# A change to a kernel

A Trainium2 kernel in Tile. Each change is traced through the code before it is run; then its result is given, and at the end why.

## The inputs

From the reference program:

~~~python
kernel_name = 'mk_gnn_resnorm_d4_gnn_r8_44db38'
~~~

The reference program's inputs, by name, type and shape:

~~~text
x: float32 [6250, 128]
src: int32 [100000]
dst: int32 [100000]
edge_attr_128: float32 [100000, 128]
edge_type_3: int32 [100000]
edge_weight: float32 [100000]
L0_gnn_u: float32 [64, 128]
L0_gnn_W0: float32 [128, 384]
L0_gnn_b0: float32 [128]
L0_gnn_W1: float32 [128, 128]
L0_gnn_b1: float32 [128]
L0_gnn_W2: float32 [128, 128]
L0_gnn_b2: float32 [128]
L0_gnn_g0: float32 [128]
L0_gnn_bt0: float32 [128]
L0_gnn_g1: float32 [128]
L0_gnn_bt1: float32 [128]
L0_gnn_g2: float32 [128]
L0_gnn_bt2: float32 [128]
L1_gnn_W: float32 [128, 128]
L1_gnn_b: float32 [128]
L2_gnn_Wmsg: float32 [3, 256, 128]
L2_gnn_bmsg: float32 [3, 128]
L2_gnn_Wupd: float32 [256, 128]
L2_gnn_bupd: float32 [128]
L2_gnn_gamma: float32 [128]
L2_gnn_beta: float32 [128]
L3_gnn_W: float32 [128, 128]
L3_gnn_b: float32 [128]
L3_gnn_gamma: float32 [128]
L3_gnn_beta: float32 [128]
~~~

## The kernel

This version passes the check below. Parts that the changes do not touch are left out, as marked.

~~~python
import math
from contextlib import ExitStack
import concourse.bass as bass
import concourse.tile as tile
from concourse import mybir
from concourse._compat import with_exitstack
from concourse.masks import make_identity
F32 = mybir.dt.float32
F16 = mybir.dt.float16
BF16 = mybir.dt.bfloat16
I32 = mybir.dt.int32
AF = mybir.ActivationFunctionType
OP = mybir.AluOpType
AX = mybir.AxisListType
N, E, D = 6250, 100000, 128
NW = 49
NP = NW * 128
NB = 13
CH = E // 128
ET = E - CH * 128
UN = 11
# ... lines 22 to 28 stand in the diff
TW = 640.0
SX = 1024.0
SY = 256.0
SWT = 4096.0
def quant(q, sg):
    q = min(max(q, 0.0), 1.0)
    return N * q * q + sg * 2.0 * N * q * math.sqrt(q * (1.0 - q) / E)
def window(c0, c1, sg=6.0, pad=3):
    lo = int(math.floor(quant(128.0 * c0 / E, -sg))) - pad
    hi = int(math.ceil(quant(128.0 * c1 / E, sg))) + pad + 1
    return max(lo, 0), min(hi, NP)
WIN = [window(c, c + 1) for c in range(NCH)]
WINB = [window(CB * b, CB * b + CB, 5.0) for b in range(NBD)]
def cols(bands, k):
    return min(512, WINB[bands - 1][1] - 512 * k)
def blocks(bands):
    return (WINB[bands - 1][1] + 511) // 512
def pairs(bands, k):
    hi = WINB[bands - 1][1]
    r = []
    for b in range(bands):
        x0, x1 = max(WINB[b][0], 512 * k), min(WINB[b][1], 512 * k + 512, hi)
# ... lines 51 to 56 stand in the diff
    return 128 * (r + 1) <= n - 4.5 * math.sqrt(n)
def ready_band(ratio, r):
    for b in range(NBD):
        if need(E / N * 128.0 * ratio * (b + 1) / NBD, r):
            return b
    return NBD - 1
LEVB = [ready_band(1.0, r) for r in range(NLEV)]
# ... lines 64 to 67 left out
class Gnn:
# ... lines 69 to 72 left out
    def setup(self):
        nc, tc, a = self.nc, self.tc, self.a
        c = self.const
        self.ident = c.tile([128, 128], F32, name="ident")
# ... lines 77 to 79 left out
        ws = ExitStack()
        wt = ws.enter_context(tc.tile_pool(name="wtmp", bufs=1))
        def load(name, src, shape, pool=c):
# ... lines 83 to 91 left out
        w0 = load("w0", a["L0_gnn_W0"], [128, 384], wt)
        w1 = load("w1", a["L0_gnn_W1"], [128, 128], wt)
        w2 = load("w2", a["L0_gnn_W2"], [128, 128], wt)
# ... lines 95 to 109 left out
        with tc.tile_pool(name="wps", bufs=2, space=bass.MemoryType.PSUM) as ps:
            def tr(name, src, pool=c):
# ... lines 112 to 138 left out
            nc.scalar.copy(self.b2[0:3, :], p[0:3, :])
        ws.close()
# ... lines 141 to 147 left out
    def load_x(self, pool):
        nc, a = self.nc, self.a
        self.xn = pool.tile([128, NW, 128], F32, name="xn")
# ... lines 151 to 163 stand in the diff
        for j in range(min(4, NW - 4 * b)):
            self.nc.tensor.transpose(p[:, 128 * j:128 * j + 128],
                                     col[:, 4 * b + j:4 * b + j + 1].to_broadcast([128, 128]), self.ident)
    def bn_fold(self, wk, h, g, bt):
        nc = self.nc
        s = wk.tile([128, NB, 6], F32, name="bns")
        for b in range(NB):
            nc.vector.bn_stats(s[:, b, :], h[:, 512 * b:min(N, 512 * b + 512)])
        mv = wk.tile([128, 2], F32, name="bnm")
        nc.vector.bn_aggr(mv, s)
        sc = wk.tile([128, 2], F32, name="bnc")
        nc.vector.tensor_scalar(sc[:, 0:1], mv[:, 1:2], EPS, None, op0=OP.add)
        nc.scalar.activation(sc[:, 0:1], sc[:, 0:1], AF.Sqrt)
        nc.vector.reciprocal(sc[:, 0:1], sc[:, 0:1])
        nc.vector.tensor_mul(sc[:, 0:1], sc[:, 0:1], g)
# ... lines 179 to 195 left out
    def rows_ap(self, d, b, k):
        return d[512 * b:512 * b + 128 * k].rearrange("(j p) d -> p j d", p=128)
    def stats_block(self, wk, b):
# ... lines 199 to 208 left out
        nc.vector.tensor_scalar(m[:, 0, :k], st[:, :, 6], 0.0, None, op0=OP.is_gt)
        nc.vector.tensor_scalar(m[:, 1, :k], m[:, 0, :k], -1.0, 1.0, op0=OP.mult, op1=OP.add)
# ... lines 211 to 215 left out
        nc.vector.tensor_scalar(st[:, :, 8], st[:, :, 5], 1.0 / SX, None, op0=OP.mult)
        nc.vector.tensor_scalar(st[:, :, 9], st[:, :, 5], 1.0 / SY, None, op0=OP.mult)
    def node_l0(self, vt, done, h=None):
        nc, tc = self.nc, self.tc
        with tc.tile_pool(name="n0p", bufs=2, space=bass.MemoryType.PSUM) as ps, tc.tile_pool(name="n0w", bufs=2) as wk, \
                tc.tile_pool(name="n0h", bufs=1) as hp:
# ... lines 222 to 228 stand in the diff
                nc.tensor.matmul(p[:, :w], self.w0a, xt[:, :w], start=True, stop=False)
                nc.tensor.matmul(p[:, :w], self.w0b, vt(ps, wk, b), start=False, stop=True)
# ... lines 231 to 237 stand in the diff
                bi = wk.tile([128, 1], F32, name="n0bi")
                nc.vector.tensor_add(bi, p[:, 0:1], self.l0b[l + 1])
                for b in range(NB):
# ... lines 241 to 243 left out
                    nc.tensor.matmul(p[:, :w], ws, h[:, s], start=True, stop=True)
                    nc.scalar.activation(h[:, s], p[:, :w], AF.Relu, bias=bi)
            sc = self.bn_fold(wk, h, self.l0g[2], self.l0t[2])
# ... lines 247 to 257 stand in the diff
            p = ps.tile([128, 4, 128], F32, name="fbp")
            for j in range(k):
                n0 = 512 * b + 128 * j
                nc.tensor.matmul(p[:, j, :], h[:, n0:n0 + 128], dg, start=True, stop=False)
                nc.tensor.matmul(p[:, j, :], self.ones, tr, start=False, stop=True)
            y = wk.tile([128, 4, 128], F32, name="fby")
            nc.vector.tensor_add(y[:, 0:k], p[:, 0:k], self.xn[:, 4 * b:4 * b + k, :])
            self.ln(wk, self.xn[:, 4 * b:4 * b + k, :], y, k)
            done(ps, wk, b, k)
    def node_l1(self, ps, wk, b, agg, sc):
# ... lines 268 to 275 left out
        with tc.issue_after(last.ins):
            xt = self.transpose_block(ps, wk, b)
# ... lines 278 to 286 left out
    def node_l2(self, ps, wk, b, agg, sc):
# ... lines 288 to 295 left out
        with tc.issue_after(last.ins):
            xt = self.transpose_block(ps, wk, b)
# ... lines 298 to 337 left out
    def finish_l3(self, h):
        nc, tc = self.nc, self.tc
        with tc.tile_pool(name="f3p", bufs=2, space=bass.MemoryType.PSUM) as ps, tc.tile_pool(name="f3w", bufs=2) as wk:
            sc = self.bn_fold(wk, h, self.l3g, self.l3t)
# ... lines 342 to 357 left out
    def front(self, sc):
        nc, tc, a, c = self.nc, self.tc, self.a, self.fc
        ident = self.ident
        self.idh = sc.tile([128, 128], F16, name="idh")
        nc.vector.tensor_copy(self.idh, ident)
        pi = c.tile([128, 3], I32, name="pi")
        nc.gpsimd.iota(pi[:, 0:1], pattern=[[0, 1]], base=0, channel_multiplier=1)
        nc.vector.tensor_scalar(pi[:, 1:2], pi[:, 0:1], 4, None, op0=OP.arith_shift_right)
        nc.vector.tensor_scalar(pi[:, 2:3], pi[:, 0:1], 15, None, op0=OP.bitwise_and)
        pf = c.tile([128, 3], F32, name="pf")
        nc.vector.tensor_copy(pf, pi)
        nc.vector.tensor_scalar(pf[:, 1:2], pf[:, 1:2], 1.0, None, op0=OP.add)
        nc.vector.tensor_scalar(pf[:, 2:3], pf[:, 2:3], 128.0, None, op0=OP.mult)
        self.iwp = sc.tile([128, CB // 2, NW, 2], F16, name="iwp")
        nc.gpsimd.iota(self.iwp, pattern=[[0, CB // 2], [1, NW], [0, 2]], base=0, channel_multiplier=0,
# ... lines 373 to 380 stand in the diff
        nc.vector.memset(self.sel, 0.0)
        nc.vector.memset(self.sel[:, 33:34], 1.0)
        self.ones16 = c.tile([128, 1], F16, name="ones16")
        nc.vector.memset(self.ones16, 1.0)
        self.ones32 = c.tile([128, 1], F32, name="ones32")
# ... lines 386 to 395 stand in the diff
        self.base = c.tile([NW, NBD + 1], F32, name="base")
        nc.vector.memset(self.base[:, 0:1], 0.0)
        self.cntb = c.tile([NW, NBD], F32, name="cntb")
        self.thr = c.tile([NW, NBD + 1], F32, name="thr")
        nc.sync.dma_start(self.thr, a["const"][4 * NCH:4 * NCH + NW * (NBD + 1)].rearrange("(w b) -> w b", w=NW))
        self.ws = sc.tile([128, NCH], F16, name="ws")
        self.V = sc.tile([128, NCH // 2, 2, 2], F16, name="V")
        self.VD = sc.tile([128, B1 * CB // 2, 3, 2], F16, name="VD")
# ... lines 404 to 412 stand in the diff
                                           ap=[[0, 128], [NCH, 4], [1, NCH]]))
            k1i = wk.tile([128, NBD, CB], I32, name="k1i", bufs=1)
            nc.gpsimd.iota(k1i, pattern=[[0, NBD], [8, CB]], base=0, channel_multiplier=0)
            k1 = wk.tile([128, NBD * CB], F32, name="k1", bufs=1)
            nc.vector.tensor_scalar(k1, k1i.rearrange("p a b -> p (a b)"), pf[:, 1:2], None, op0=OP.add)
# ... lines 418 to 420 left out
            for g in range(8):
                r0 = 102 * g
                R = min(102, NCH - r0)
# ... lines 424 to 438 left out
                nc.vector.tensor_scalar(f[:R, 0], f[:R, 0], float(NP - 1), None, op0=OP.min)
                nc.vector.scalar_tensor_tensor(f[:R, 5], f[:R, 2], float(NP), f[:R, 0], op0=OP.mult, op1=OP.add)
                def tr(src):
                    p = ps.tile([128, 128], F32, name="sm")
                    nc.tensor.transpose(p[:, :R], src, ident[:R, :R])
                    return p[:, :R]
                def pr(x):
                    return x.rearrange("p (c i) -> p c i", i=2)
                sl = slice(r0, r0 + R)
                Vv = self.V.rearrange("p c v i -> p v c i")[:, :, r0 // 2:(r0 + R) // 2, :]
                nc.scalar.copy(self.ws[:, sl], tr(f[:R, 3, :]))
                nc.vector.tensor_scalar(Vv[:, 1], pr(tr(f[:R, 4, :])), pf[:, 2:3], None, op0=OP.add)
                nc.vector.tensor_copy(Vv[:, 0], pr(k1[:, sl]))
                nc.vector.tensor_copy(self.six[:, sl], tr(f[:R, 0, :]))
# ... lines 453 to 458 stand in the diff
                    self.check(wk, v, 0.0, OP.is_lt)
                    self.check(wk, v, win[0:n, q, r0:r0 + r1] if n == 128 else win[0:n, q, r0 + r1 - 1:r0 + r1], OP.is_ge)
                both(self.dl[:, r0:r0 + full], 1, 128, full)
                nd = min(R, B1 * CB - r0)
                if nd > 0:
                    both(db[:, :nd], 3, 128, nd)
                if g == 7:
# ... lines 466 to 483 stand in the diff
        wsv = self.ws.rearrange("p (c i) -> p c i", i=2)
        C2 = slice(17 * b, 17 * b + 17)
        oh = w.tile([128, 17, NW, 2], F16, name="oh")
        nc.vector.tensor_tensor(oh, wsv[:, C2, None, :].to_broadcast([128, 17, NW, 2]), self.iwp, op=OP.is_equal)
        T = ps.tile([128, 512], F32, name="sm")
        for cc in range(CB):
            nc.tensor.matmul(T[0:CB, 0:NW], self.sel[:, 33 - cc:67 - cc], oh[:, cc // 2, :, cc % 2],
                             start=(cc == 0), stop=(cc == CB - 1))
        Ts = w.tile([CB, NW], F16, name="Ts")
        nc.scalar.copy(Ts, T[0:CB, 0:NW])
        cp = ps.tile([128, 512], F32, name="sm")
        nc.tensor.matmul(cp[0:CB, 0:NW], self.U[0:CB, 0:CB], Ts, start=True, stop=True)
        Cs = w.tile([CB, NW], F16, name="Cs")
        nc.scalar.copy(Cs, cp[0:CB, 0:NW])
        cn = ps.tile([128, 512], F32, name="sm")
        nc.tensor.matmul(cn[0:NW, 0:1], Ts, self.ones16[0:CB], start=True, stop=True)
        nc.vector.tensor_copy(self.cntb[:, b:b + 1], cn[0:NW, 0:1])
        nc.vector.tensor_add(self.base[:, b + 1:b + 2], self.base[:, b:b + 1], self.cntb[:, b:b + 1])
        ixf = w.tile([NW, 1], F32, name="ixf")
        nc.vector.scalar_tensor_tensor(ixf, self.base[:, b:b + 1], float(LROW - 128), self.wsb, op0=OP.min, op1=OP.add)
        ix = w.tile([NW, 1], I32, name="ix")
        nc.vector.tensor_copy(ix, ixf)
        prod = w.tile([128, 17, NW, 2], F16, name="prod", bufs=1)
        for q in range(4):
            k = min(5, 17 - 5 * q)
# ... lines 509 to 531 stand in the diff
            cl = self.cell[:, b]
# ... lines 533 to 548 stand in the diff
        nc.vector.tensor_add(L[:, 0], L[:, 0], L[:, 1])
        lp = ps.tile([128, 512], F32, name="sm")
        nc.tensor.transpose(lp[0:NW, 0:128], L[:, 0], self.ident)
# ... lines 552 to 555 left out
    def load_level(self, r, w, ps):
# ... lines 557 to 562 left out
        nc.tensor.transpose(p[:, 0:NW], lf, self.ident[0:NW, 0:NW])
        Li = w.tile([128, 3, NW], I32, name="lvL")
        nc.vector.tensor_copy(Li[:, 0], p[:, 0:NW])
        nc.vector.tensor_scalar(Li[:, 1], Li[:, 0], 7, None, op0=OP.arith_shift_right)
        nc.vector.tensor_scalar(Li[:, 2], Li[:, 0], 127, None, op0=OP.bitwise_and)
# ... lines 568 to 578 stand in the diff
            k = min(3, NW - t0)
            acc = ps.tile([128, 3, 130], F32, name="acc")
            first = True
# ... lines 582 to 596 stand in the diff
            if kk == 0:
                continue
            d = self.S[:, t0:t0 + kk, :]
            if gi == 0:
                nc.scalar.copy(d, acc[:, 0:kk, 0:129])
            else:
                nc.vector.tensor_add(d, d, acc[:, 0:kk, 0:129])
    def l0(self, h1, srt):
        nc, tc = self.nc, self.tc
        groups = [[0], [1], [2, 3], [4, 5, 6], list(range(7, NLEV))]
        with tc.tile_pool(name="gat", bufs=2) as w, tc.tile_pool(name="srp", bufs=2, space=bass.MemoryType.PSUM) as ps:
            sw = srt.enter_context(tc.tile_pool(name="srt", bufs=2, side="right"))
            nxt = 0
            for gi, rs in enumerate(groups):
# ... lines 611 to 615 left out
                lev = {r: self.load_level(r, w, ps) for r in rs}
# ... lines 617 to 620 left out
                if nxt == NBD and srt is not None:
                    srt.close()
                    srt = None
                    hp = h1.enter_context(tc.tile_pool(name="hl1p", bufs=1, side="right"))
                    self.hl1 = hp.tile([128, NW, 2, 128], F16, name="hl1")
                    self.z3 = self.hl1.rearrange("p a b c -> p (a b c)").bitcast(F32).rearrange("p (a c) -> p a c", c=128)
                    self.load_x(hp)
            self.check(w, self.cntb, 128.0, OP.is_gt)
            self.check(w, self.base[:, 1:NBD + 1], self.thr[:, 0:NBD], OP.is_lt)
            self.check(w, self.base[:, NBD:NBD + 1], self.thr[:, NBD:NBD + 1], OP.is_gt)
    def mlp(self):
        nc = self.nc
        rc = self.rc
        nc.vector.tensor_scalar(rc, self.S[:, :, 128], 1.0, None, op0=OP.max)
        nc.vector.reciprocal(rc, rc)
        def vt(ps, wk, b):
# ... lines 637 to 643 stand in the diff
            nc.vector.tensor_copy(t[:, 0:128 * k], p[:, 0:128 * k])
            return t[:, 0:128 * k]
        def done(ps, wk, b, k):
            self.store_hl(self.hl1, self.t1d, b, k)
        self.node_l0(vt, done, h=self.S.rearrange("p w d -> p (w d)"))
    def store_hl(self, hl, d, b, k):
        nc = self.nc
        x = self.xn[:, 4 * b:4 * b + k, :]
        t = hl[:, 4 * b:4 * b + k]
        nc.scalar.activation(t[:, :, 0, :], x, AF.Copy, scale=SX)
        nc.vector.scalar_tensor_tensor(t[:, :, 1, :], x, SX, t[:, :, 0, :], op0=OP.mult, op1=OP.subtract)
        if d is not None:
            nc.sync.dma_start(self.rows_ap(d, b, k), t.rearrange("p j h d -> p j (h d)"))
    def build(self):
        nc, tc = self.nc, self.tc
        wk, ps = self.bw, self.bp
        for k in range(blocks(B1)):
            specs = [("t", B1, F16, self.at[k])]
            if k < blocks(B2):
# ... lines 663 to 719 stand in the diff
        table = {1: self.t1d, 2: self.t2d, 3: self.t3d}[l]
        nbd = {1: B1, 2: B2, 3: B3}[l]
        c0 = CB * nbd
        kd = blocks(nbd)
        WG = 7
        with tc.tile_pool(name="lw", bufs=2) as wk, tc.tile_pool(name="lp", bufs=1, space=bass.MemoryType.PSUM) as ps:
# ... lines 726 to 731 left out
            tails = {b: [c for c in range(c0, NCH) if touch(c, b)] for b in range(NB)}
            acc, sta, dfin = {}, {}, set()
            def bank(b):
                if b not in acc:
                    if tails[b]:
                        acc[b] = ps.tile([128, 512], F32, name="lacc", bufs=2)
                        nc.tensor.matmul(acc[b], zero[:, 0:128], zero, start=True, stop=False, skip_group_check=True)
                    else:
                        acc[b] = ps.tile([128, 512], F32, name="lS0" if l == 2 else "ld", bufs=2 if l == 3 else 1)
# ... lines 741 to 760 left out
            def dense(b):
                n = cols(nbd, b)
                if l == 2:
                    S = [ps.tile([128, 512], F32, name=f"lS{v}", bufs=1) for v in range(3)]
                else:
                    A = bank(b)
                for w0 in range(0, NW, WG):
# ... lines 768 to 779 left out
                    for j in range(WG):
                        ws = w0 + j
# ... lines 782 to 795 left out
                if l == 2:
                    sv = []
                    for v in range(3):
                        sv.append(wk.tile([128, 512], F32, name="sv", bufs=3))
                        nc.scalar.activation(sv[v][:, 0:n], S[v][:, 0:n], AF.Copy, scale=SY / SX * (1.0 if v == 0 else 2.0 ** 24))
                    for v in range(3):
                        nc.tensor.matmul(bank(b)[:, 0:n], self.ms[:, v, :], sv[v][:, 0:n], start=(v == 0 and not tails[b]),
                                         stop=False, skip_group_check=True)
                dfin.add(b)
# ... lines 805 to 809 left out
            gen = (x for b in dorder for x in dense(b))
            done = 0
            def stat_bank(b):
# ... lines 813 to 821 stand in the diff
            for i, c in enumerate(range(c0, NCH)):
                lo, hi = WIN[c]
                if l < 3:
                    g = wk.tile([128, 256], F16, name="tg", bufs=12)
                else:
                    g = wk.tile([128, 128], F32, name="tg3", bufs=12)
# ... lines 828 to 835 stand in the diff
                    nc.vector.tensor_scalar(o[:, 0:hi - lo], self.iof[:, 0:hi - lo], self.dl[:, c:c + 1],
                                            self.wt[:, c:c + 1], op0=OP.is_equal, op1=OP.mult)
                    parts = [g]
                for b in range(lo // 512, (hi - 1) // 512 + 1):
                    x0, x1 = max(lo, 512 * b), min(hi, 512 * b + 512)
                    for part in parts:
# ... lines 842 to 848 stand in the diff
                    if tails[b][-1] <= c and (b >= kd or b in dfin):
                        fin.remove(b)
                        finish(b)
            for _ in gen:
# ... lines 853 to 856 left out
            self.finish_l3(h)
    def take_stats(self, ps, wk, b, sta):
# ... lines 859 to 872 stand in the diff
    def y_block(self, ps, wk, b):
        nc = self.nc
        k = min(4, NW - 4 * b)
        xt = self.transpose_block(ps, wk, b)
        for j in range(k):
            n0 = 512 * b + 128 * j
            p = ps.tile([128, 3, 128], F32, name="yps", bufs=1)
            nc.tensor.matmul(p, xt[:, 128 * j:128 * j + 128], self.m2, start=True, stop=True)
            t = wk.tile([128, 3, 2, 128], F16, name="yhl")
            nc.scalar.activation(t[:, :, 0, :], p, AF.Copy, scale=SY)
            nc.vector.scalar_tensor_tensor(t[:, :, 1, :], p, SY, t[:, :, 0, :], op0=OP.mult, op1=OP.subtract)
            nc.sync.dma_start(self.t2d.rearrange("(t n) d -> n t d", t=3)[n0:n0 + 128],
                              t.rearrange("p t h d -> p t (h d)"))
    def fast(self):
        nc, tc, dr = self.nc, self.tc, self.dram
        self.t1d = dr.tile([NP, 256], F16, name="t1d")
        self.t2d = dr.tile([3 * NP, 256], F16, name="t2d")
        self.t3d = dr.tile([NP, 128], F32, name="t3d")
        self.at = [dr.tile([128, NW, cols(B1, k)], F16, name=f"at{k}") for k in range(blocks(B1))]
        self.ae = [dr.tile([128, NW, cols(B2, k)], I32, name=f"ae{k}") for k in range(blocks(B2))]
        self.aw = [dr.tile([128, NW, cols(B3, k)], F32, name=f"aw{k}") for k in range(blocks(B3))]
        with tc.tile_pool(name="fc", bufs=1) as self.fc:
# ... lines 895 to 900 left out
            self.front(srt.enter_context(tc.tile_pool(name="sc", bufs=1, side="right")))
            h1 = ExitStack()
# ... lines 903 to 910 stand in the diff
                self.mlp()
                with tc.tile_pool(name="hsw", bufs=2) as wk, \
                        tc.tile_pool(name="hsp", bufs=1, space=bass.MemoryType.PSUM) as ps:
                    self.head_stats(ps, wk)
                self.build()
# ... lines 916 to 922 stand in the diff
            sq = wk.tile([128, 3, 128], F32, name="gdq")
            nc.scalar.activation(sq, self.m2, AF.Square)
# ... lines 925 to 931 left out
            nc.vector.tensor_scalar(v, s[:, 0:384], 300.0, None, op0=OP.is_gt)
# ... lines 933 to 941 left out
    def gen_agg(self, dst, M, seg, lhs, nper=1):
        nc, tc = self.nc, self.tc
        HB = 7
        with tc.tile_pool(name="gc", bufs=1) as gc, tc.tile_pool(name="gk", bufs=2) as gk, \
                tc.tile_pool(name="gp", bufs=1, space=bass.MemoryType.PSUM) as gp:
            zero = gc.tile([128, 512], F32, name="gz")
            nc.vector.memset(zero, 0.0)
            io = gc.tile([128, 512 * HB], F32, name="gio")
            for half in range(2):
# ... lines 951 to 953 left out
                nc.gpsimd.iota(io, pattern=[[1, 512 * HB]], base=n0, channel_multiplier=0,
                               allow_small_or_imprecise_dtypes=True)
                acc = gp.tile([128, HB, 512], F32, name="gacc")
                for b in range(nb):
                    nc.tensor.matmul(acc[:, b, :], zero[:, 0:128], zero, start=True, stop=False, skip_group_check=True)
                def body(e0, rows, per):
# ... lines 960 to 964 left out
                    for u in range(per):
                        l = get(u)
                        oh = gk.tile([128, 512 * HB], F32, name="goh")
# ... lines 968 to 995 left out
    def lhs_stats(self):
        nc, a = self.nc, self.a
        def f(gk, e0, rows, per):
            ty = self.ld(gk, "gty", a["edge_type_3"], e0, rows, per, I32)
# ... lines 1000 to 1032 left out
    def general(self):
# ... lines 1034 to 1037 left out
        with tc.tile_pool(name="gagg", bufs=1) as ga:
# ... lines 1039 to 1062 left out
            with tc.tile_pool(name="gnp", bufs=2, space=bass.MemoryType.PSUM) as ps, tc.tile_pool(name="gnw", bufs=2) as wk:
                for b in range(NB):
                    self.node_l1(ps, wk, b, blk(b), 5)
                    k = min(4, NW - 4 * b)
                    xt = self.transpose_block(ps, wk, b)
# ... lines 1068 to 1081 left out
            with tc.tile_pool(name="gnh", bufs=1) as hp:
                h = hp.tile([128, NP], F32, name="h3")
                with tc.tile_pool(name="gnp", bufs=2, space=bass.MemoryType.PSUM) as ps, tc.tile_pool(name="gnw", bufs=2) as wk:
                    for b in range(NB):
# ... lines 1086 to 1088 left out
                        for j in range(k):
                            nc.scalar.activation(z[:, j, :], self.xn[:, 4 * b + j, :], AF.Copy,
                                                 scale=self.st[:, 4 * b + j, 6:7])
                            nc.tensor.transpose(p[:, 128 * j:128 * j + 128], z[:, j, :], self.ident)
# ... lines 1093 to 1096 left out
    def rows_to_cols(self, agg, m, c0):
        nc = self.nc
        with self.tc.tile_pool(name="rtc", bufs=2, space=bass.MemoryType.PSUM) as ps:
            for w in range(NW):
                p = ps.tile([128, 512], F32, name="rc")
                nc.tensor.transpose(p[:, 0:m], agg[0:m, 128 * w:128 * w + 128], self.ident[0:m, 0:m])
                nc.vector.tensor_copy(self.st[:, w, c0:c0 + m], p[:, 0:m])
# ... lines 1104 to 1109 stand in the diff
        g.fast()
    if mode == "general":
        g.general()
    elif mode == "both":
        with tc.If(g.guard() > 0):
            g.general()
_INS = ['x', 'src', 'dst', 'edge_attr_128', 'edge_type_3', 'edge_weight', 'L0_gnn_u', 'L0_gnn_W0', 'L0_gnn_b0',
# ... lines 1117 to 1147 left out
~~~

## The check

Each version is built for the chip and then run in the instruction-level simulator with its race detector on. The run must end, and the outputs must be finite and agree with the reference within bounds. A version can fail by a data race, a semaphore race, a deadlock, NaN or inf, wrong values, a read of memory that it has not written, or a refusal by the build. The simulator fills memory that was never written with NaN and refuses most reads of bytes that still belong to an earlier tile. Tile gives a tile its slot at its first write; tiles of one tag take their slots in the order in which the code first writes them, while other ready work may be reordered; a deadlock over slots is found when the kernel is built.

## Change 1, to the kernel above

~~~diff
--- before.py
+++ after.py
@@ -22,7 +22,7 @@
 EPS = 1e-5
 NBD, CB, NCH = 23, 34, 782
 LROW = 2304
-NG = 16
+NG = 10
 NLEV = 17
 NST = 10
 B1, B2, B3 = 18, 14, 15
@@ -51,6 +51,7 @@
         if x0 < x1:
             r.append((b, x0, x1))
     return r
+RC = max(sum(x1 - x0 for _, x0, x1 in pairs(B1, k)) for k in range(blocks(B1)))
 def touch(c, b):
     return WIN[c][0] < min(512 * b + 512, NP) and WIN[c][1] > 512 * b
 def need(n, r):
@@ -151,13 +152,13 @@
         nc.vector.memset(self.xn[:, NW - 1, :], 0.0)
         nc.scalar.dma_start(self.xn[:, 0:NW - 1, :], a["x"][0:128 * (NW - 1)].rearrange("(w p) d -> p w d", p=128))
         nc.scalar.dma_start(self.xn[0:N - 128 * (NW - 1), NW - 1, :], a["x"][128 * (NW - 1):N])
-    def transpose_block(self, ps, wk, b):
+    def transpose_block(self, ps, wk, b, bufs=2):
         nc = self.nc
         k = min(4, NW - 4 * b)
         p = ps.tile([128, 512], F32, name="xtr", bufs=1)
         for j in range(k):
             nc.tensor.transpose(p[:, 128 * j:128 * j + 128], self.xn[:, 4 * b + j, :], self.ident)
-        t = wk.tile([128, 512], F32, name="xt")
+        t = wk.tile([128, 512], F32, name="xt", bufs=bufs)
         nc.scalar.copy(t[:, 0:128 * k], p[:, 0:128 * k])
         return t
     def bcast(self, p, col, b):
@@ -222,7 +223,7 @@
             if h is None:
                 h = hp.tile([128, NP], F32, name="h")
             for b in range(NB):
-                xt = self.transpose_block(ps, wk, b)
+                xt = self.transpose_block(ps, wk, b, bufs=1)
                 w = min(512, NP - 512 * b)
                 s = slice(512 * b, 512 * b + w)
                 p = ps.tile([128, 512], F32, name="n0")
@@ -231,7 +232,7 @@
                 nc.scalar.activation(h[:, s], p[:, :w], AF.Relu, bias=self.b0)
             for l in range(2):
                 sc = self.bn_fold(wk, h, self.l0g[l], self.l0t[l])
-                ws = wk.tile([128, 128], F32, name="n0ws")
+                ws = wk.tile([128, 128], F32, name="n0ws", bufs=1)
                 nc.vector.tensor_scalar(ws, self.w12[l], sc[:, 0:1], None, op0=OP.mult)
                 p = ps.tile([128, 512], F32, name="n0")
                 nc.tensor.matmul(p[:, 0:1], self.w12[l], sc[:, 1:2], start=True, stop=True)
@@ -247,11 +248,11 @@
             self.finish_bn(ps, wk, h, sc, done)
     def finish_bn(self, ps, wk, h, sc, done):
         nc = self.nc
-        dg = wk.tile([128, 128], F32, name="fbd")
+        dg = wk.tile([128, 128], F32, name="fbd", bufs=1)
         nc.vector.tensor_scalar(dg, self.ident, sc[:, 0:1], None, op0=OP.mult)
         p = ps.tile([128, 512], F32, name="fbp")
         nc.tensor.transpose(p[0:1, 0:128], sc[:, 1:2], self.ident)
-        tr = wk.tile([1, 128], F32, name="fbt")
+        tr = wk.tile([1, 128], F32, name="fbt", bufs=1)
         nc.scalar.copy(tr, p[0:1, 0:128])
         for b in range(NB):
             k = min(4, NW - 4 * b)
@@ -373,8 +374,10 @@
                        allow_small_or_imprecise_dtypes=True)
         self.io = c.tile([128, 648], F16, name="io")
         nc.gpsimd.iota(self.io, pattern=[[1, 648]], base=0, channel_multiplier=0, allow_small_or_imprecise_dtypes=True)
-        self.iof = c.tile([128, 256], F32, name="iof")
-        nc.vector.tensor_copy(self.iof, self.io[:, 0:256])
+        self.iop = c.tile([128, 648, 2], F16, name="iop")
+        nc.vector.tensor_copy(self.iop, self.io[:, :, None].to_broadcast([128, 648, 2]))
+        self.iof = c.tile([128, 176], F32, name="iof")
+        nc.vector.tensor_copy(self.iof, self.io[:, 0:176])
         self.U = sc.tile([128, 128], F16, name="U")
         nc.vector.tensor_scalar(self.U, self.io[:, 0:128], pf[:, 0:1], None, op0=OP.is_gt)
         self.sel = sc.tile([128, 67], F16, name="sel")
@@ -386,10 +389,6 @@
         nc.vector.memset(self.ones32, 1.0)
         self.zero16 = c.tile([128, 512], F16, name="zero16")
         nc.vector.memset(self.zero16, 0.0)
-        self.rsel = sc.tile([CB, CB, 128], F16, name="rsel")
-        nc.gpsimd.iota(self.rsel, pattern=[[1, CB], [0, 128]], base=0, channel_multiplier=0,
-                       allow_small_or_imprecise_dtypes=True)
-        nc.vector.tensor_scalar(self.rsel, self.rsel, pf[0:CB, 0:1], None, op0=OP.is_equal)
         self.wsb = sc.tile([NW, 1], F32, name="wsb")
         nc.vector.tensor_scalar(self.wsb, pf[0:NW, 0:1], float(LROW), None, op0=OP.mult)
         self.lst = self.dram.tile([NW * LROW, 1], I32, name="lst")
@@ -404,9 +403,9 @@
         self.six = c.tile([128, NCH], I32, name="six")
         self.yix = c.tile([128, NCH], I32, name="yix")
         self.dl = c.tile([128, NCH], F32, name="dl")
+        self.dh = c.tile([128, NCH], F16, name="dh")
         self.wt = c.tile([128, NCH], F32, name="wt")
-        self.sta = c.tile([128, NCH, 6], F16, name="sta")
-        nc.vector.memset(self.sta[:, :, 0], 1.0)
+        self.sta = c.tile([128, NCH, 5], F16, name="sta")
         with tc.tile_pool(name="fw", bufs=2) as wk, tc.tile_pool(name="fp", bufs=2, space=bass.MemoryType.PSUM) as ps:
             win = wk.tile([128, 4, NCH], F32, name="win", bufs=1)
             nc.sync.dma_start(win, bass.AP(tensor=a["const"].tensor, offset=a["const"].offset,
@@ -453,6 +452,7 @@
                 nc.vector.tensor_copy(self.yix[:, sl], tr(f[:R, 5, :]))
                 pd = tr(f[:R, 1, :])
                 nc.vector.tensor_sub(self.dl[:, sl], pd, win[:, 0, sl])
+                nc.vector.tensor_copy(self.dh[:, sl], self.dl[:, sl])
                 db = wk.tile([128, 102], F32, name="db")
                 nc.vector.tensor_sub(db[:, :R], pd, win[:, 2, sl])
                 def both(v, q, n, r1):
@@ -466,18 +466,18 @@
                     both(self.dl[0:ET, r0 + full:r0 + R], 1, ET, R)
                 ty = tr(f[:R, 2, :])
                 for q in range(3):
-                    nc.vector.tensor_scalar(self.sta[:, sl, 1 + q], ty, float(q), None, op0=OP.is_equal)
+                    nc.vector.tensor_scalar(self.sta[:, sl, q], ty, float(q), None, op0=OP.is_equal)
                 pw = tr(wf[:R, :])
                 nc.scalar.copy(self.wt[:, sl], pw)
-                nc.scalar.activation(self.sta[:, sl, 4], pw, AF.Copy, scale=SWT)
-                nc.vector.scalar_tensor_tensor(self.sta[:, sl, 5], pw, SWT, self.sta[:, sl, 4], op0=OP.mult, op1=OP.subtract)
+                nc.scalar.activation(self.sta[:, sl, 3], pw, AF.Copy, scale=SWT)
+                nc.vector.scalar_tensor_tensor(self.sta[:, sl, 4], pw, SWT, self.sta[:, sl, 3], op0=OP.mult, op1=OP.subtract)
                 if nd > 0:
                     Dv = self.VD.rearrange("p c v i -> p v c i")[:, :, r0 // 2:(r0 + nd) // 2, :]
                     nc.vector.tensor_scalar(db[:, :nd], db[:, :nd], 0.0, TW - 1.0, op0=OP.max, op1=OP.min)
                     nc.vector.scalar_tensor_tensor(Dv[:, 0], pr(ty[:, :nd]), TW, pr(db[:, :nd]), op0=OP.mult, op1=OP.add)
                     nc.vector.tensor_scalar(Dv[:, 0], Dv[:, 0], 1.0, None, op0=OP.add)
-                    nc.scalar.copy(Dv[:, 1], pr(self.sta[:, r0:r0 + nd, 4]))
-                    nc.scalar.copy(Dv[:, 2], pr(self.sta[:, r0:r0 + nd, 5]))
+                    nc.scalar.copy(Dv[:, 1], pr(self.sta[:, r0:r0 + nd, 3]))
+                    nc.scalar.copy(Dv[:, 2], pr(self.sta[:, r0:r0 + nd, 4]))
     def sort_band(self, b, w, ps):
         nc = self.nc
         NV = 5 if b < B1 else 2
@@ -509,23 +509,30 @@
             S = ps.tile([128, 5, NW, 2], F32, name="S")
             nc.tensor.matmul(S[:, 0:k], self.U, oh[:, 5 * q:5 * q + k], start=True, stop=False, skip_group_check=True)
             for j in range(2 * k):
-                nc.tensor.matmul(S[:, j // 2, :, j % 2], self.rsel[:, 10 * q + j, :], Cs, start=False,
+                nc.tensor.matmul(S[:, j // 2, :, j % 2], self.idh[0:CB, 10 * q + j:10 * q + j + 1].to_broadcast([CB, 128]), Cs, start=False,
                                  stop=(j == 2 * k - 1), skip_group_check=True)
             nc.vector.tensor_mul(prod[:, 5 * q:5 * q + k], oh[:, 5 * q:5 * q + k], S[:, 0:k])
         sp = ps.tile([128, 512], F32, name="sm")
         for j in range(NW):
             nc.tensor.matmul(sp[:, 0:CB], self.idh, prod[:, :, j, :], start=(j == 0), stop=(j == NW - 1))
-        sl = w.tile([128, CB], F32, name="sl")
-        nc.scalar.copy(sl, sp[:, 0:CB])
-        pv = w.tile([128, 17, NV, NW, 2], F16, name="pv", bufs=1)
-        for v in range(NV):
-            src = self.V[:, C2, v, None, :] if v < 2 else self.VD[:, C2, v - 2, None, :]
-            nc.vector.tensor_tensor(pv[:, :, v], oh, src.to_broadcast([128, 17, NW, 2]), op=OP.mult)
+        sl = w.tile([128, CB // 2, 2], F16, name="sl")
+        nc.scalar.copy(sl.rearrange("p a b -> p (a b)"), sp[:, 0:CB])
+        os = w.tile([128, CB // 2, 128, 2], F16, name="os", bufs=1)
+        for h0, h1 in ((0, 8), (8, 17)):
+            n = h1 - h0
+            nc.vector.tensor_tensor(os[:, h0:h1], self.iop[:, None, 0:128, :].to_broadcast([128, n, 128, 2]),
+                                    sl[:, h0:h1, None, :].to_broadcast([128, n, 128, 2]), op=OP.is_equal)
         ce = ps.tile([128, 512], F32, name="sm")
-        for cc in range(CB):
-            os = w.tile([128, 128], F16, name="os", bufs=6)
-            nc.vector.tensor_scalar(os, self.io[:, 0:128], sl[:, cc:cc + 1], None, op0=OP.is_equal)
-            nc.tensor.matmul(ce[:, 0:NV * NW], os, pv[:, cc // 2, :, :, cc % 2], start=(cc == 0), stop=(cc == CB - 1))
+        for h0, h1 in ((0, 9), (9, 17)):
+            n = h1 - h0
+            pv = w.tile([128, 9, 5, NW, 2], F16, name="pv", bufs=1)
+            for v in range(NV):
+                src = self.V[:, :, v] if v < 2 else self.VD[:, :, v - 2]
+                nc.vector.tensor_tensor(pv[:, 0:n, v], oh[:, h0:h1],
+                                        src[:, 17 * b + h0:17 * b + h1, None, :].to_broadcast([128, n, NW, 2]), op=OP.mult)
+            for cc in range(2 * h0, 2 * h1):
+                nc.tensor.matmul(ce[:, 0:NV * NW], os[:, cc // 2, :, cc % 2], pv[:, cc // 2 - h0, 0:NV, :, cc % 2],
+                                 start=(cc == 0), stop=(cc == CB - 1))
         cs = w.tile([128, NV, NW], F32, name="cs")
         nc.scalar.copy(cs.rearrange("p a b -> p (a b)"), ce[:, 0:NV * NW])
         if b < B1:
@@ -533,16 +540,18 @@
             i2 = w.tile([128, 2, NW], I32, name="i2")
             nc.vector.tensor_copy(i2[:, 0], cs[:, 1])
             nc.vector.tensor_scalar(i2[:, 1], i2[:, 0], 127, None, op0=OP.bitwise_and)
-            nc.vector.tensor_copy(cl[:, 0], i2[:, 1])
+            nc.vector.tensor_copy(cl[:, 0, 0:NW], i2[:, 1])
             gt = w.tile([128, 4, NW], F32, name="gt")
             nc.vector.tensor_scalar(gt[:, 0], cs[:, 2], TW, None, op0=OP.is_gt)
             nc.vector.tensor_scalar(gt[:, 1], cs[:, 2], 2.0 * TW, None, op0=OP.is_gt)
             nc.vector.tensor_add(gt[:, 2], gt[:, 0], gt[:, 1])
-            nc.vector.scalar_tensor_tensor(cl[:, 1], gt[:, 2], -TW, cs[:, 2], op0=OP.mult, op1=OP.add)
-            nc.vector.scalar_tensor_tensor(gt[:, 2], cs[:, 2], 0.0, gt[:, 0], op0=OP.is_gt, op1=OP.subtract)
-            nc.vector.tensor_sub(gt[:, 3], gt[:, 0], gt[:, 1])
-            nc.vector.scalar_tensor_tensor(cl[:, 2], gt[:, 3], 65536.0, gt[:, 2], op0=OP.mult, op1=OP.add)
-            nc.vector.tensor_copy(cl[:, 3:5], cs[:, 3:5])
+            nc.vector.scalar_tensor_tensor(cl[:, 1, 0:NW], gt[:, 2], -TW, cs[:, 2], op0=OP.mult, op1=OP.add)
+            if b < B2:
+                nc.vector.scalar_tensor_tensor(gt[:, 2], cs[:, 2], 0.0, gt[:, 0], op0=OP.is_gt, op1=OP.subtract)
+                nc.vector.tensor_sub(gt[:, 3], gt[:, 0], gt[:, 1])
+                nc.vector.scalar_tensor_tensor(self.celle[:, b, 0:NW], gt[:, 3], 65536.0, gt[:, 2], op0=OP.mult, op1=OP.add)
+            if b < B3:
+                nc.vector.tensor_copy(cl[:, 2:4, 0:NW], cs[:, 3:5])
         L = w.tile([128, 2, NW], F32, name="L")
         nc.vector.tensor_scalar(L[:, 0], cs[:, 0], 0.0, float(4352 * 128 * b), op0=OP.is_gt, op1=OP.mult)
         nc.vector.scalar_tensor_tensor(L[:, 1], cs[:, 0], 2048.0, cs[:, 1], op0=OP.mult, op1=OP.add)
@@ -568,11 +577,10 @@
         f = w.tile([128, 3, NW], F32, name="lvg")
         nc.vector.tensor_scalar(f[:, 0], Li[:, 1], -16.0, 0.0, op0=OP.add, op1=OP.max)
         nc.vector.tensor_scalar(f[:, 1], Li[:, 1], 0.0, 1000.0, op0=OP.is_equal, op1=OP.mult)
-        sl = w.tile([128, NW], F32, name="lvs", bufs=11)
-        nc.vector.tensor_add(sl, f[:, 1], Li[:, 2])
+        nc.vector.tensor_add(self.slv[:, :, r], f[:, 1], Li[:, 2])
         ei = w.tile([128, NW], I32, name="lve", bufs=11)
         nc.vector.tensor_copy(ei, f[:, 0])
-        return ei, sl
+        return ei
     def l0_group(self, gi, rs, lev, w, ps):
         nc, a = self.nc, self.a
         for t0 in range(0, NW, 3):
@@ -582,15 +590,21 @@
             for j in range(k):
                 ws = t0 + j
                 rr = [r for r in rs if ws < NW - 1 or r < LEV48]
+                oh = {}
+                for q in range(0, len(rr), 4):
+                    n = len(rr[q:q + 4])
+                    o = w.tile([128, 4, 128], F32, name="goh", bufs=2)
+                    nc.vector.tensor_tensor(o[:, 0:n], self.iof[:, None, 0:128].to_broadcast([128, n, 128]),
+                                            self.slv[:, ws, rr[q]:rr[q] + n, None].to_broadcast([128, n, 128]), op=OP.is_equal)
+                    for i in range(n):
+                        oh[rr[q] + i] = o[:, i]
                 for i, r in enumerate(rr):
-                    ei, sl = lev[r]
+                    ei = lev[r]
                     g = self.G[:, self.ng % NG]
                     self.ng += 1
                     nc.gpsimd.indirect_dma_start(out=g[:, 0:128], out_offset=None, in_=a["edge_attr_128"],
                                                  in_offset=bass.IndirectOffsetOnAxis(ap=ei[:, ws:ws + 1], axis=0))
-                    o = w.tile([128, 128], F32, name="goh", bufs=4)
-                    nc.vector.tensor_scalar(o, self.iof[:, 0:128], sl[:, ws:ws + 1], None, op0=OP.is_equal)
-                    nc.tensor.matmul(acc[:, j, 0:129], o, g[:, 0:129], start=first, stop=(i == len(rr) - 1),
+                    nc.tensor.matmul(acc[:, j, 0:129], oh[r], g[:, 0:129], start=first, stop=(i == len(rr) - 1),
                                      skip_group_check=True)
                     first = False
             kk = k if rs[0] < LEV48 or t0 + k < NW else k - 1
@@ -637,7 +651,7 @@
             k = min(4, NW - 4 * b)
             p = ps.tile([128, 512], F32, name="vtp", bufs=1)
             for j in range(k):
-                v = wk.tile([128, 128], F32, name="ve")
+                v = wk.tile([128, 128], F32, name="ve", bufs=1)
                 nc.vector.tensor_scalar(v, self.S[:, 4 * b + j, 0:128], rc[:, 4 * b + j:4 * b + j + 1], None, op0=OP.mult)
                 nc.tensor.transpose(p[:, 128 * j:128 * j + 128], v, self.ident)
             t = wk.tile([128, 512], F32, name="vtt", bufs=1)
@@ -663,57 +677,82 @@
                 specs.append(("e", B2, I32, self.ae[k]))
             if k < blocks(B3):
                 specs.append(("w", B3, F32, self.aw[k]))
-            stage = {}
-            for ws in range(NW):
-                par = {b: (x0, x1) for b, x0, x1 in pairs(B1, k)}
-                rhs, oh = {}, {}
-                for b, (x0, x1) in par.items():
-                    o = wk.tile([128, 512], F16, name="br", bufs=10)
-                    l0 = WINB[b][0]
-                    nc.vector.tensor_scalar(o[:, 0:x1 - x0], self.io[:, x0 - l0 + 1:x1 - l0 + 1],
-                                            self.cell[:, b, 1, ws:ws + 1], None, op0=OP.is_equal)
-                    rhs[b] = o
+            for w0 in range(0, NW, 4):
+                wn = min(4, NW - w0)
+                w2 = (wn + 1) // 2
+                par = pairs(B1, k)
+                def pv(x):
+                    return x[:, w0:w0 + 2 * w2].rearrange("p (a i) -> p a i", i=2)
+                rhs, hot = {}, {}
+                off = 0
+                r = wk.tile([128, 2, RC, 2], F16, name="br", bufs=2)
+                for b, x0, x1 in par:
+                    n, l0 = x1 - x0, WINB[b][0]
+                    rhs[b] = r[:, 0:w2, off:off + n, :]
+                    off += n
+                    nc.vector.tensor_tensor(rhs[b], self.iop[:, None, x0 - l0 + 1:x1 - l0 + 1, :].to_broadcast([128, w2, n, 2]),
+                                            pv(self.cell[:, b, 1])[:, :, None, :].to_broadcast([128, w2, n, 2]), op=OP.is_equal)
+                    hot[b] = wk.tile([128, 2, 128, 2], F16, name="bh", bufs=9)
+                    nc.vector.tensor_tensor(hot[b][:, 0:w2], self.iop[:, None, 0:128, :].to_broadcast([128, w2, 128, 2]),
+                                            pv(self.cell[:, b, 0])[:, :, None, :].to_broadcast([128, w2, 128, 2]), op=OP.is_equal)
                 for nm, nb, dt, dst in specs:
                     nco = cols(nb, k)
                     bs = pairs(nb, k)
-                    p = ps.tile([128, 512], F32, name="bA", bufs=2)
-                    todo = [(b, x0, x1, q) for b, x0, x1 in bs for q in {"t": (-1,), "e": (2,), "w": (3, 4)}[nm]]
-                    for i, (b, x0, x1, q) in enumerate(todo):
-                        l = wk.tile([128, 128], BF16 if nm == "e" else F16, name="bl" + nm, bufs=4)
-                        if q < 0:
-                            nc.vector.tensor_scalar(l, self.io[:, 0:128], self.cell[:, b, 0, ws:ws + 1], None, op0=OP.is_equal)
-                        else:
-                            nc.vector.tensor_scalar(l, self.io[:, 0:128], self.cell[:, b, 0, ws:ws + 1],
-                                                    self.cell[:, b, q, ws:ws + 1], op0=OP.is_equal, op1=OP.mult)
-                        nc.tensor.matmul(p[:, x0 - 512 * k:x1 - 512 * k], l, rhs[b][:, 0:x1 - x0], start=(i == 0),
-                                         stop=(i == len(todo) - 1), skip_group_check=True)
-                    if ws % 2 == 0:
-                        stage[nm] = wk.tile([128, 2, 512], dt, name="bs" + nm, bufs=2)
-                    nc.scalar.activation(stage[nm][:, ws % 2, 0:nco], p[:, 0:nco], AF.Copy,
-                                         scale=1.0 / SWT if nm == "w" else 1.0)
-                    if ws % 2 == 1 or ws == NW - 1:
-                        w0 = ws - ws % 2
-                        nc.sync.dma_start(dst[:, w0:ws + 1, :], stage[nm][:, 0:ws + 1 - w0, 0:nco])
+                    todo = []
+                    for b, x0, x1 in bs:
+                        for m in self.masks(nm, b):
+                            l = hot[b]
+                            if m is not None:
+                                l = wk.tile([128, 2, 128, 2], BF16 if nm == "e" else F16, name="bl" + nm,
+                                            bufs=8 if nm == "e" else 14)
+                                nc.vector.tensor_tensor(l[:, 0:w2], hot[b][:, 0:w2],
+                                                        pv(m)[:, :, None, :].to_broadcast([128, w2, 128, 2]), op=OP.mult)
+                            todo.append((b, x0, x1, l))
+                    for j in range(wn):
+                        if j % 2 == 0:
+                            stage = wk.tile([128, 2, 512], dt, name="bs" + nm, bufs=2)
+                        p = ps.tile([128, 512], F32, name="bA", bufs=2)
+                        for i, (b, x0, x1, l) in enumerate(todo):
+                            nc.tensor.matmul(p[:, x0 - 512 * k:x1 - 512 * k], l[:, j // 2, :, j % 2],
+                                             rhs[b][:, j // 2, 0:x1 - x0, j % 2], start=(i == 0),
+                                             stop=(i == len(todo) - 1), skip_group_check=True)
+                        nc.scalar.activation(stage[:, j % 2, 0:nco], p[:, 0:nco], AF.Copy,
+                                             scale=1.0 / SWT if nm == "w" else 1.0)
+                        if j % 2 == 1 or j == wn - 1:
+                            j0 = j - j % 2
+                            nc.sync.dma_start(dst[:, w0 + j0:w0 + j + 1, :], stage[:, 0:j + 1 - j0, 0:nco])
+    def masks(self, nm, b):
+        if nm == "t":
+            return [None]
+        if nm == "e":
+            return [self.celle[:, b]]
+        return [self.cell[:, b, 2], self.cell[:, b, 3]]
     def head_stats(self, ps, wk):
         nc = self.nc
         self.hblk = [b for b in range(NB) if all(c < CB * B1 for c in range(NCH) if touch(c, b))]
         for b in self.hblk:
             sta = ps.tile([128, 512], F32, name="lsta", bufs=1)
             nc.tensor.matmul(sta, self.zero16[:, 0:128], self.zero16, start=True, stop=False, skip_group_check=True)
-            for c in range(NCH):
-                if touch(c, b):
-                    self.stat_chunk(wk, sta, b, c)
+            cs = [c for c in range(NCH) if touch(c, b)]
+            for i in range(0, len(cs), 2):
+                self.stat_chunks(wk, sta, b, cs[i:i + 2])
             self.take_stats(ps, wk, b, sta)
-    def stat_chunk(self, wk, sta, b, c, o=None):
-        nc = self.nc
-        lo, hi = WIN[c]
-        x0, x1 = max(lo, 512 * b), min(hi, 512 * b + 512)
-        if o is None:
-            o = wk.tile([128, 256], F16, name="so", bufs=4)
-            nc.vector.tensor_scalar(o[:, x0 - lo:x1 - lo], self.io[:, x0 - lo:x1 - lo], self.dl[:, c:c + 1], None,
-                                    op0=OP.is_equal)
-        nc.tensor.matmul(sta[0:6, x0 - 512 * b:x1 - 512 * b], self.sta[:, c, :], o[:, x0 - lo:x1 - lo],
-                         start=False, stop=False, skip_group_check=True)
+    def hot2(self, wk, cs):
+        nc = self.nc
+        w = max(WIN[c][1] - WIN[c][0] for c in cs)
+        o = wk.tile([128, 176, 2], F16, name="o2", bufs=4)
+        n = len(cs)
+        nc.vector.tensor_tensor(o[:, 0:w, 0:n], self.iop[:, 0:w, 0:n],
+                                self.dh[:, None, cs[0]:cs[0] + n].to_broadcast([128, w, n]), op=OP.is_equal)
+        return [o[:, :, i] for i in range(n)]
+    def stat_chunks(self, wk, sta, b, cs, os=None):
+        nc = self.nc
+        for c, o in zip(cs, os or self.hot2(wk, cs)):
+            lo, hi = WIN[c]
+            x0, x1 = max(lo, 512 * b), min(hi, 512 * b + 512)
+            if x0 < x1:
+                nc.tensor.matmul(sta[0:5, x0 - 512 * b:x1 - 512 * b], self.sta[:, c, :], o[:, x0 - lo:x1 - lo],
+                                 start=False, stop=False, skip_group_check=True)
     def layer(self, l):
         nc, tc = self.nc, self.tc
         ix = self.yix if l == 2 else self.six
@@ -813,9 +852,9 @@
                 if b not in sta:
                     sta[b] = ps.tile([128, 512], F32, name="lsta", bufs=2)
                     nc.tensor.matmul(sta[b], zero[:, 0:128], zero, start=True, stop=False, skip_group_check=True)
-                    for c in range(c0):
-                        if touch(c, b):
-                            self.stat_chunk(wk, sta[b], b, c)
+                    cs = [c for c in range(c0) if touch(c, b)]
+                    for i in range(0, len(cs), 2):
+                        self.stat_chunks(wk, sta[b], b, cs[i:i + 2])
                 return sta[b]
             nt = NCH - c0
             fin = [b for b in range(NB) if tails[b]]
@@ -828,8 +867,9 @@
                 nc.gpsimd.indirect_dma_start(out=g, out_offset=None, in_=table,
                                              in_offset=bass.IndirectOffsetOnAxis(ap=ix[:, c:c + 1], axis=0))
                 if l < 3:
-                    o = wk.tile([128, 256], F16, name="to", bufs=4)
-                    nc.vector.tensor_scalar(o[:, 0:hi - lo], self.io[:, 0:hi - lo], self.dl[:, c:c + 1], None, op0=OP.is_equal)
+                    if i % 2 == 0:
+                        pair = self.hot2(wk, list(range(c, min(NCH, c + 2))))
+                    o = pair[i % 2]
                     parts = [g[:, 0:128], g[:, 128:256]]
                 else:
                     o = wk.tile([128, 256], F32, name="to3", bufs=4)
@@ -842,7 +882,7 @@
                         nc.tensor.matmul(bank(b)[:, x0 - 512 * b:x1 - 512 * b], part, o[:, x0 - lo:x1 - lo],
                                          start=False, stop=False, skip_group_check=True)
                     if l == 1 and b not in self.hblk:
-                        self.stat_chunk(wk, stat_bank(b), b, c, o)
+                        self.stat_chunks(wk, stat_bank(b), b, [c], [o])
                 while done * nt < (i + 1) * steps and next(gen, None) is None and done < steps:
                     done += 1
                 for b in list(fin):
@@ -859,14 +899,16 @@
         nc = self.nc
         k = min(4, NW - 4 * b)
         t = wk.tile([8, 512], F32, name="tst")
-        nc.scalar.copy(t[0:6], sta[0:6])
+        nc.scalar.copy(t[0:5], sta[0:5])
         p = ps.tile([128, 4, 8], F32, name="xtr", bufs=1)
         for j in range(k):
-            nc.tensor.transpose(p[:, j, 0:6], t[0:6, 128 * j:128 * j + 128], self.ident[0:6, 0:6])
+            nc.tensor.transpose(p[:, j, 0:5], t[0:5, 128 * j:128 * j + 128], self.ident[0:5, 0:5])
         s = self.st[:, 4 * b:4 * b + k]
-        nc.vector.tensor_copy(s[:, :, 0:4], p[:, 0:k, 0:4])
+        nc.vector.tensor_copy(s[:, :, 1:4], p[:, 0:k, 0:3])
+        nc.vector.tensor_add(s[:, :, 0], s[:, :, 1], s[:, :, 2])
+        nc.vector.tensor_add(s[:, :, 0], s[:, :, 0], s[:, :, 3])
         t2 = wk.tile([128, 4, 2], F32, name="tst2")
-        nc.vector.tensor_copy(t2[:, 0:k], p[:, 0:k, 4:6])
+        nc.vector.tensor_copy(t2[:, 0:k], p[:, 0:k, 3:5])
         nc.vector.tensor_add(s[:, :, 4], t2[:, 0:k, 0], t2[:, 0:k, 1])
         nc.vector.tensor_scalar(s[:, :, 4], s[:, :, 4], 1.0 / SWT, None, op0=OP.mult)
         self.stats_block(wk, b)
@@ -903,8 +945,12 @@
             with tc.tile_pool(name="l0s", bufs=1) as sp, tc.tile_pool(name="bw", bufs=2) as self.bw, \
                     tc.tile_pool(name="bp", bufs=2, space=bass.MemoryType.PSUM) as self.bp:
                 self.S = sp.tile([128, NW, 129], F32, name="S0")
-                self.cell = sp.tile([128, B1, 5, NW], F32, name="cell")
+                self.cell = sp.tile([128, B1, 4, NW + 1], F16, name="cell")
+                self.celle = sp.tile([128, B2, NW + 1], BF16, name="celle")
+                nc.vector.memset(self.cell[:, :, :, NW:NW + 1], 0.0)
+                nc.vector.memset(self.celle[:, :, NW:NW + 1], 0.0)
                 self.G = sp.tile([128, NG, 132], F32, name="G")
+                self.slv = sp.tile([128, NW, NLEV], F32, name="slv")
                 self.ng = 0
                 nc.vector.memset(self.G[:, :, 128:129], 1.0)
                 self.l0(h1, srt)
@@ -916,7 +962,15 @@
             with h1, tc.tile_pool(name="hp", bufs=1) as self.hp:
                 self.hl2 = self.hp.tile([128, NW, 2, 128], F16, name="hl2")
                 for l in (1, 2, 3):
+                    if self.stop == l:
+                        break
                     self.layer(l)
+                if self.stop:
+                    for b in range(NB):
+                        if b < NB - 1:
+                            nc.sync.dma_start(self.rows_ap(self.out, b, 4), self.xn[:, 4 * b:4 * b + 4, :])
+                        else:
+                            nc.sync.dma_start(self.out[512 * b:N], self.xn[0:N - 512 * b, 4 * b, :])
     def guard(self):
         nc, tc = self.nc, self.tc
         with tc.tile_pool(name="gdp", bufs=1, space=bass.MemoryType.PSUM) as ps, tc.tile_pool(name="gdw", bufs=1) as wk:
@@ -1104,6 +1158,9 @@
 @with_exitstack
 def kernel_body(ctx: ExitStack, tc: tile.TileContext, a: dict, out: bass.AP, mode="both"):
     g = Gnn(ctx, tc, a, out)
+    g.stop = 0
+    if mode.startswith("stop"):
+        g.stop = int(mode[4:])
     g.setup()
     g.alloc_state()
     if mode != "general":
~~~

### Trace

1. Hunks in order.
- `NG` goes 16→10, so G has ten slots.
- `RC` is new, a width for tag "br".
- `transpose_block` gains `bufs`. Tags "xt", "n0ws", "fbd", "fbt" and "ve" become single in the MLP.
- `iop` [128,648,2] F16 is new, `iof` shrinks to 176, and `rsel` is removed.
- `dh` F16 is new, and `sta` has 5 columns instead of 6.
- `sort_band`: selector from `idh`, F16 `sl`, one `os` tile, `pv` in two parts. Cells become F16 plus BF16 `celle`.
- `slv` replaces "lvs", and "goh" holds four levels with bufs=2.
- `build` works on four windows at a time: tags br, bh, ble, blw.
- `hot2`/`stat_chunks` share tag "o2". `take_stats` reads 5 rows.
- `stop` mode is added.

2. Does 176 cover each window? Width is the quantile spread plus padding. The spread term is 24·6250·q^1.5·(1−q)^0.5/316.2, at most 154.05 near q=0.75, and the mean term adds about 12. Their sum peaks near 166.1. Floor and ceil give at most 168, and padding 3+3+1 makes 175. Both `iof[:, 0:hi - lo]` in layer 3 and `o2` [128,176,2] hold it. Any use of `iof` in the omitted lines cannot be checked.

3. Does `hot2` take the right chunks? It reads `self.dh[:, None, cs[0]:cs[0] + n]`, so a list must be consecutive. `WIN` rises with c except for hi near 6250 (6255 before the last), which is far above the last boundary 6144. Each touch list is therefore one run. An odd list ends with n=1 and reads only `o[:, :, 0]`. In the layer, `c0` is 34·nbd, so `i % 2` begins a pair at c0, and `nt` is even. Each chunk slices within its own width, which `w`, the pair's maximum, covers.

4. Is `dh` exact? In-window differences are integers below 176. Larger ones may round above 2048 but cannot become 0..175. The padding destination of the last chunk is set in omitted lines; a value above 65504 would become inf there, which the printed lines do not show.

5. `take_stats`: rows 0..2 are types, 3..4 weight parts. `s[:, :, 1:4]` takes `p[:, 0:k, 0:3]`, column 0 is the sum of the three, and columns 3:5 go to `t2`. An edge of type 0, 1 or 2 is counted once, as the former ones column did. The matmul output `sta[0:5,...]` falls in the bank opened by the zero matmul, so all its columns are written.

6. Could the shared tag "o2" deadlock? In layer 1 a pair tile P is written, then `stat_bank(b)` may run a long series of `hot2` tiles before P's last matmul. P holds one of four slots, and the other three turn over as their own matmuls retire. Slots come from a free pool, not a fixed ring, so P's slot is never required for the series. First writes keep code order: P first, then the series. No cycle results.

7. `sort_band` selector: `self.idh[0:CB, 10 * q + j:...]` broadcast gives a [34,128] stationary, each column the unit vector of row 10q+j. Against `Cs` it yields row 10q+j of `Cs` on all partitions, as `rsel` did. Last index: q=3, k=2, j=3 gives 33. Both operands start at partition 0 and are F16.

8. `os`/`pv`: h ranges (0,8),(8,17) fill `os` fully. The `pv` parts cover pairs 0..8 and 9..16, so cc runs 0..17 then 18..33. Start is at 0, stop at 33. Part two indexes `cc // 2 - 9` from 0 to 7 in nine places. With NV=2 only `0:NV` is written and read. The second `pv` waits for the first part's matmuls, which need nothing later. `V` reaches 17·22+17=391 and `VD` 17·18=306, exactly their sizes. Operands have at most three free dims. Rank values of at most 128 that matter are exact in F16.

9. Cells: column 1 is at most 640 and column 0 at most 127, exact in F16. Weight parts came from F16 values picked by a one-hot, so they return exactly. `celle` values are 0, 1 or 65536, exact in BF16, and the product is written in BF16 rather than F16, which would overflow. `celle` is written for b<14 and columns 2:4 for b<15, matching `masks` on `pairs(B2)` and `pairs(B3)`.

10. `build` edge: w0=48 gives wn=1, w2=1, and `x[:, 48:50]` reads column 49. The memsets of `NW:NW + 1` wrote it in both tiles before the sort. Columns up to 48 come from the sort. Middle trip w0=24: wn=4, w2=2, j=0..3 picks `j // 2`, `j % 2`, the stage is renewed at j=0 and 2, and DMAs store two windows each.

11. Slots in `build`, block 0: band 6 starts near 426 less spread, while band 7 starts at 580−28−3=549, above 512. So bands 0..6 are live: 7 of 9 "bh", 7 of 8 "ble", 14 of 14 "blw". Block 1 has bands 6..9, and later ones at most about four. All fit, "blw" exactly. `off` never passes `RC`, since `RC` is the maximum of the same sum. x0 does not depend on the number of bands, so prefixes of `rhs[b]` are aligned.

12. `l0_group`: the last group has 10 levels, so three "goh" tiles against two slots. The third write waits for the matmuls of levels 7..10. Those need only the first tile and gathers, whose G slots are freed by earlier matmuls. Other ready work proceeds, so it closes. `rr` stays consecutive because the filter keeps a prefix, making `slv[:, ws, rr[q]:rr[q] + n]` correct. `load_level` writes each column before the group reads it. Ten G slots under one tile rely on tracked dependencies, and `ng % NG` still matches the allocation.

13. Space: "bw" grows to roughly 64 KB (bh 9 KiB, ble 8, blw 14, br about 12, stages 20). Offsets are cells −9, G −3, rsel −8.5 during the sort, and MLP singles about −4. The total needs the constants and `ln` tiles, which are omitted, so no sum can be formed. It may be near the 208 KiB that the Trainium skill's SBUF page gives as usable, leaving a real but unproved risk of refusal.

14. `stop` is 0 for "both", so all layers run and the debug store is skipped.

15. Weighing: no printed line yields a fault. Riskiest new access is the pair-padded read of column 49 in `cell`/`celle`, closed by `nc.vector.memset(self.cell[:, :, :, NW:NW + 1], 0.0)` and its twin. Residual doubts rank as space first, then the "o2" slots, then the padding value in F16. The forecast is a pass.

Verdict before the run: it passes the check (chance of passing: 79 in 100).

### Result

The version passed the check.

## Why change 1 passed

A near version read memory that it had not written, or went out of bounds:

~~~text
RuntimeError: Attempt to read data for sbuf tensor cell_766 (id: 145) accessed memory that's potentially conflicting with
  - lz_296 (line 417, id: 81)
~~~

From that version to this one:

~~~diff
--- before.py
+++ after.py
@@ -948,4 +948,6 @@
                 self.cell = sp.tile([128, B1, 4, NW + 1], F16, name="cell")
                 self.celle = sp.tile([128, B2, NW + 1], BF16, name="celle")
+                nc.vector.memset(self.cell[:, :, :, NW:NW + 1], 0.0)
+                nc.vector.memset(self.celle[:, :, NW:NW + 1], 0.0)
                 self.G = sp.tile([128, NG, 132], F32, name="G")
                 self.slv = sp.tile([128, NW, NLEV], F32, name="slv")
~~~

The new `build` handles windows in pairs, and `NW` is 49. At `w0=48`, `wn=1` and `w2=1`, so `x[:, w0:w0 + 2 * w2]` reads columns 48 and 49 of each cell row. `sort_band` writes only `0:NW`, columns 0 to 48. Column 49 exists because the tiles are declared `NW + 1` wide; its only printed writers are `nc.vector.memset(self.cell[:, :, :, NW:NW + 1], 0.0)` and the matching memset of `celle`.

The near version differs by exactly those two lines. Its message says that a read of `cell_766` met bytes potentially conflicting with the older tile `lz_296`. The message names no reading instruction; the padded read in `build` is the likely one, as no other printed read of `cell` reaches column 49. `celle` has the same gap, but it is not named.

The deciding rule is the checker's, stated under "The check" and seen in the message: most reads of bytes still belonging to an earlier tile are refused. The arithmetic comes from the code. At `w0=48` only `j=0` runs, so the matmuls take lane 0 and the values made from column 49 are never used. Missing memsets would therefore probably leave a chip's results unchanged (not run).

The trace in hindsight. Step 10 decided it: it found the read of column 49 at `w0=48` and the two memsets that write it, and step 15 named it as the riskiest access. The window width of 175, the 7 of 9 "bh" and 14 of 14 "blw" slots, selector row 33 and the cell saving of about 9 KB all recount correctly. Step 13 lists space changes without `slv`, 49·17·4 = 3332 bytes, and `iop`, 648·2·2 = 2592 bytes, and could form no total because lines are left out. Step 4's padding value also rests on left-out lines. The pass settles that the build found space and no slot deadlock over "o2" or "goh", and that the outputs are finite and in bounds for these inputs.

To carry over. When a loop over an odd number of columns is rewritten to read pairs, compute the last trip's read range, then find the line that writes the padding column of every tile read that way, even if no result uses that lane.
